# A change to a kernel

A Trainium2 kernel in raw Bass. Each change is traced through the code before it is run; then its result is given, and at the end why.

## The inputs

From the reference program:

~~~python
kernel_name = 'mk_seq_postln_d2_jaxref_r8_7d7fcf'
~~~

The reference program's inputs, by name, type and shape:

~~~text
L0_attn_x: float32 [8, 256, 128]
L0_attn_Wq: float32 [128, 128]
L0_attn_bq: float32 [128]
L0_attn_Wk: float32 [128, 128]
L0_attn_bk: float32 [128]
L0_attn_Wv: float32 [128, 128]
L0_attn_bv: float32 [128]
L0_attn_Wo: float32 [128, 128]
L0_attn_bo: float32 [128]
L0_ffn_Ws: float32 [128, 8]
L0_ffn_bs: float32 [8]
L0_ffn_W1: float32 [8, 128, 512]
L0_ffn_b1: float32 [8, 512]
L0_ffn_W2: float32 [8, 512, 128]
L0_ffn_b2: float32 [8, 128]
L1_attn_Wq: float32 [128, 128]
L1_attn_bq: float32 [128]
L1_attn_Wl: float32 [128, 32]
L1_attn_bl: float32 [32]
L1_attn_Wk: float32 [32, 128]
L1_attn_bk: float32 [128]
L1_attn_Wv: float32 [32, 128]
L1_attn_bv: float32 [128]
L1_attn_Wo: float32 [128, 128]
L1_attn_bo: float32 [128]
L1_ffn_keys: float32 [16, 128]
L1_ffn_w1: float32 [16, 512, 128]
L1_ffn_b1: float32 [16, 512]
L1_ffn_w2: float32 [16, 128, 512]
L1_ffn_b2: float32 [16, 128]
L1_ffn_rw: float32 [16, 128]
L1_ffn_rb: float32 [16]
~~~

## The kernel

This version passes the check below. Parts that the changes do not touch are left out, as marked.

~~~python
from contextlib import ExitStack
import numpy as np
import concourse.bass as bass
from concourse import mybir
F32 = mybir.dt.float32
F16 = mybir.dt.float16
BF16 = mybir.dt.bfloat16
I32 = mybir.dt.int32
ALU = mybir.AluOpType
ACT = mybir.ActivationFunctionType
AX = mybir.AxisListType
P = 128
TOK = 2048
NT = TOK // P
L = 256
NB = TOK // L
H = 16
HD = 8
HP = 32
NJ = H // 4
NROW = 3 * HD
MUNIT = 64.0
SCALE = float(np.float32(1.0) / np.sqrt(np.float32(HD)))
# ... lines 24 to 37 left out
EARLY = 12
TURN = [(0, 4), (4, 8), (8, 12), (12, 14), (14, 16)]
WB, W2AT = F, F + NF
WROW = W2AT + F
FIRST, LAST = -6, 4
# ... lines 43 to 52 stand in the diff
        def sb(name, shape, dt=F32):
            return ctx.enter_context(nc.sbuf_tensor(name, shape, dt))
        def sem(name):
            return ctx.enter_context(nc.semaphore(name))
        ident = sb("ident", [P, P])
        ident_h = sb("ident_h", [P, P], F16)
# ... lines 59 to 69 left out
        wo = [sb("wo0", [P, P]), sb("wo1", [P, P])]
        bo = [sb("bo0", [P, P]), sb("bo1", [P, P])]
        XB = sb("XB", [P, NT, P])
# ... lines 73 to 85 left out
        X = sb("X", [P, NT, P])
        XT = sb("XT", [P, TOK])
        Y = sb("Y", [P, NT, P])
        stats = sb("stats", [P, NT, 6])
# ... lines 90 to 99 left out
        aug = [sb(f"aug{i}", [P, 2, 2 * H, HP], F16) for i in range(2)]
# ... lines 101 to 103 left out
        QT2 = sb("QT2", [P, NJ, L], F16)
        mx = sb("mx", [P, 2, H])
        mneg = sb("mneg", [P, 2, H])
        prob = sb("prob", [P, 8, 2, L])
        OT = sb("OT", [P, 2, 2, L])
        rden = sb("rden", [P, 2, 16])
        on = sb("on", [P, 2, H, HD])
        oxT = sb("oxT", [P, L])
# ... lines 112 to 143 left out
        part = [flat[:, int(a):int(b)] for a, b in zip(cuts[:-1], cuts[1:])]
# ... lines 145 to 162 left out
        before = sb("before", [P, P], BF16)
# ... lines 164 to 190 left out
        bank = [ctx.enter_context(nc.psum_tensor(f"bank{i}", [P, 512], F32)) for i in range(8)]
        half = [b[:, :].bitcast(F16) for b in bank]
        S1B, STB, OTB, M5, M6, M7 = (0, 1), (2, 3), 4, 5, 6, 7
        consts_in = sem("consts_in")
        weights_in = sem("weights_in")
# ... lines 196 to 206 left out
        split_step = sem("split_step")
        aug_ready = sem("aug_ready")
# ... lines 209 to 213 left out
        kb_dve = sem("kb_dve")
        bias_step = sem("bias_step")
        rows_ready = sem("rows_ready")
        xb_ready = sem("xb_ready")
        s1_done = sem("s1_done")
        s1_used = sem("s1_used")
        m_step = sem("m_step")
        m_ready = sem("m_ready")
        tq2_done = sem("tq2_done")
        tq2_ready = sem("tq2_ready")
        st_done = sem("st_done")
        exp_done = sem("exp_done")
        av_done = sem("av_done")
# ... lines 227 to 229 left out
        on_ready = sem("on_ready")
        ox_done = sem("ox_done")
        ox_ready = sem("ox_ready")
        pj_done = sem("pj_done")
        y_ready = sem("y_ready")
        batch_stats = sem("batch_stats")
# ... lines 236 to 305 left out
        N_FIRST, N_CONST, N_WEIGHT = 3, 18, 15
        def qk_of(lay, par):
            return (qk, rt1)[par] if lay == 1 else qk
        def st_bank(b, v):
            return bank[(STB + S1B)[v % 4] if last_batch(b) else STB[v % 2]]
# ... lines 311 to 545 left out
        def _(pool):
# ... lines 547 to 571 left out
            def scale(n):
# ... lines 573 to 610 left out
            def pool_slots(lay, j, s):
# ... lines 612 to 616 left out
                if is_tile(lay, j - 4):
# ... lines 618 to 625 left out
                    elif 4 <= j - 4 < NJT[0] - 2:
                        nc.gpsimd.indirect_dma_start(sums_d[sum_buffer(j - 4)], to, slot, None,
                                                     compute_op=ALU.add).then_inc(here, 16)
                    else:
                        nc.gpsimd.indirect_dma_start(sums_d[sum_buffer(j - 4)], to, slot, None).then_inc(here, 16)
            def place_of_each_choice(n):
# ... lines 632 to 634 left out
                nc.gpsimd.tensor_scalar(cum[0][:, at, Z:Z + E1],
                                        selz[:, 1:1 + E1 * NT].rearrange("p (e t) -> p t e", t=NT)[:, at, :], float(TOK),
                                        None, ALU.mult).then_inc(rank_step, 1)
                for r in range(4):
                    a, sh = r % 2, 1 << r
                    pool.wait_ge(rank_step, 6 * n + r + 1)
                    nc.gpsimd.tensor_tensor(cum[1 - a][:, at, Z:Z + E1], cum[a][:, at, Z:Z + E1],
                                            cum[a][:, at, Z - sh:Z + E1 - sh], ALU.add).then_inc(rank_step, 1)
                pool.wait_ge(rank_step, 6 * n + 5)
                nc.gpsimd.tensor_tensor(dest[:, at, :], cum[0][:, at, Z:Z + E1],
                                        row_base[:, at].unsqueeze(2).to_broadcast([P, m, E1]),
                                        ALU.add).then_inc(rank_step, 1)
            pool.wait_ge(first_in, 16 * N_FIRST)
            for lay in range(2):
                if lay == 0:
# ... lines 650 to 652 left out
                    pool.wait_ge(weights_in, 16 * N_WEIGHT)
# ... lines 654 to 672 left out
                if lay == 1:
                    tail_squares(1, EARLY, NT)
                    pool.wait_ge(consts_in, 16 * N_CONST)
# ... lines 676 to 681 left out
        def _(pe):
            def s1(lay, i, par, u):
                g = i + NB * lay
                qt, j, qp = u // 8, (u % 8) // 2, u % 2
                if u == 0:
                    pe.wait_ge(tq_ready, g + 1)
                if u in (0, 4):
                    pe.wait_ge(kb_act, 2 * g + u // 4 + 1)
                    pe.wait_ge(kb_dve, 2 * g + u // 4 + 1)
                if not (isinstance(i, int) and g == 0 and u < 2):
                    pe.wait_ge(s1_used, 16 * g + u - 1)
                nc.tensor.matmul(bank[S1B[u % 2]][:, :], QT[par][:, j, P * qt:P * qt + P],
                                 KB[par][:, j, 2 * qp:2 * qp + 2, :], start=True, stop=True).then_inc(s1_done, 1)
            def st(lay, b, par, v):
                g = b + NB * lay
                j, q = v // 4, v % 4
                if v in (0, 8):
                    pe.wait_ge(tq2_ready, 2 * g + v // 8 + 1)
                if last_batch(b) and v in (2, 3):
                    pe.wait_ge(s1_used, 16 * g + 16)
                elif last_batch(b) and v > 3:
                    pe.wait_ge(exp_done, 16 * g + v - 3)
                elif not (isinstance(b, int) and g == 0 and v < 2):
                    pe.wait_ge(exp_done, 16 * g + v - 1)
                for kt in range(2):
                    last = nc.tensor.matmul(st_bank(b, v)[:, L * kt:L * kt + L],
                                            KB[par][:, j, q, P * kt:P * kt + P], QT2[:, j, :],
                                            start=True, stop=True)
                last.then_inc(st_done, 1)
            def av(lay, b, par, j, kt):
                g = b + NB * lay
                if kt == 0:
# ... lines 714 to 719 left out
                    pe.wait_ge(exp_done, 16 * g + 4 * j + 4)
                for q in range(4):
                    last = nc.tensor.matmul(bank[OTB][HP * q:HP * q + HP, L * (j % 2):L * (j % 2) + L],
                                            vaug[par][:, kt, 4 * j + q, :], prob[:, (4 * j + q) % 8, kt, :],
                                            start=(kt == 0), stop=(kt == 1))
                if kt == 1:
                    last.then_inc(av_done, 1)
# ... lines 727 to 799 stand in the diff
                return xr[:, par, at:at + n]
            def xr_wait(lay, b, par):
                if not (isinstance(b, int) and b < 2):
                    pe.wait_ge(xr_ready[par], 8 * (b - par) + 8 * (NB - 2) * lay)
            def m5_read(b, g):
                if not (isinstance(b, int) and b < 2):
                    pe.wait_ge(tq_ready, g - 1)
                    if not (isinstance(b, int) and b <= 2):
                        pe.wait_ge(tq2_ready, 2 * (g - 2))
            def front_latent(lay, b, par):
                g = b + NB * lay
                xr_wait(lay, b, par)
                m5_read(b, g)
                nc.tensor.matmul(latent_bank(b)[:, 0:L], wl1[:, :], stream(b, par, 0, L), start=True,
                                 stop=True).then_inc(lat_done, 1)
            def front_proj(lay, b, par, t):
# ... lines 816 to 840 left out
            def query_transposes(lay, b, par):
                g = b + NB * lay
                pe.wait_ge(aug_ready, g + 1)
                if not (isinstance(b, int) and b in (0, NB - 1)):
                    pe.wait_ge(qkv_ready, 2 * g + 4)
                for j in range(NJ):
                    for t in range(2):
                        last = nc.tensor.transpose(half[M5][:, L * j + P * t:L * j + P * t + P],
                                                   aug[par][:, t, 4 * j:4 * j + 4, :], ident_h[:, :])
                last.then_inc(tq_done, 1)
            def key_transposes(lay, b, par):
                g = b + NB * lay
                if not (isinstance(b, int) and b == 0):
                    pe.wait_ge(kb_act, 2 * g)
                    pe.wait_ge(kb_dve, 2 * g)
                for j in range(NJ):
                    for t in range(2):
                        last = nc.tensor.transpose(half[M6][:, L * j + P * t:L * j + P * t + P],
                                                   aug[par][:, t, H + 4 * j:H + 4 * j + 4, :], ident_h[:, :])
                last.then_inc(tk_done, 1)
            def tail_turn(lay, n):
# ... lines 862 to 866 left out
                elif n < 3:
# ... lines 868 to 884 left out
            def tail_turns(lay, i, u):
                if i == NB:
# ... lines 887 to 890 left out
                    if u == 7:
                        pe.wait_ge(tq2_ready, 2 * (NB - 1 + NB * lay) + 2)
# ... lines 893 to 964 left out
            def pe_slots(lay, j, s):
                k = j + NJT[0] * lay
                if is_tile(lay, j + 2):
# ... lines 968 to 970 left out
                    nc.tensor.transpose(slot_bank(0, q), xg[:, q, 0:P], ident[:, :]).then_inc(tp_done, 1)
# ... lines 972 to 1009 left out
            for lay in range(2):
                if lay == 0:
# ... lines 1012 to 1022 left out
                    query_transposes(lay, 0, 0)
                    key_transposes(lay, 0, 0)
                else:
                    join_turn(0)
                    pe.wait_ge(join_xt, 1)
                    front_latent(lay, 0, 0)
                    pe.wait_ge(bias_step, 14)
                    for t in range(2):
                        front_query(0, 0, t)
                    pe.wait_ge(lat_ready, 1)
                    for t in range(2):
                        front_latent_product(0, t)
                    front_latent(lay, 1, 1)
# ... lines 1036 to 1054 stand in the diff
                    pe.wait_ge(prob_ready, 2)
                    nc.tensor.transpose(bank[4][:, 0:P], pr0, ident[:, :]).then_inc(prob_turned, 1)
                    for it in range(NBITS // 2):
                        pe.wait_ge(cnt_ready, it + 1)
                        nc.tensor.matmul(bank[6][:, 0:3], same_col[:, :], cnt[:, 0:3], start=True,
                                         stop=True).then_inc(count_done, 1)
                    pe.wait_ge(thr_ready, 1)
                    nc.tensor.transpose(bank[4][:, 0:P], thr_wide[:, :], ident[:, :]).then_inc(thr_turned, 1)
# ... lines 1063 to 1070 left out
                    last.then_inc(rank_done, 1)
                slot_table(lay)
                pe.wait_ge(w_in, 48 * (E0 + E1 * lay))
                slot_steps(lay, pe, lambda j, s: pe_slots(lay, j, s))
                if lay == 1:
# ... lines 1076 to 1130 stand in the diff
                if not (isinstance(b, int) and g == 0):
                    act.wait_ge(bt_done, 2 * g + pair - 1)
                nc.scalar.copy(OT[:, pair, :, :], bank[OTB][:, :]).then_inc(ot_ready, 1)
            def lat_evac(b):
                act.wait_ge(lat_done, b + 1)
                if not isinstance(b, int) or b > 0:
                    act.wait_ge(proj_done, 2 * (b + NB))
                nc.scalar.activation(latT[0:LAT, :], latent_bank(b)[0:LAT, 0:L], ACT.Identity,
                                     bias=bl1[:, 0:1]).then_inc(lat_ready, 1)
            def keys_evac(lay, b, par, pair):
                g = b + NB * lay
                act.wait_ge(tk_done, g + 1)
                if not (isinstance(b, int) and g < 2):
                    act.wait_ge(st_done, 16 * (g - 2) + 8 * pair + 8)
                for q in range(2):
                    rows, js = slice(HP * q, HP * q + HP), slice(2 * pair, 2 * pair + 2)
                    last = nc.scalar.copy(KB[par][rows, js, q, :],
                                          half[M6][rows, 2 * L * pair:2 * L * pair + 2 * L].rearrange(
                                              "p (j k) -> p j k", j=2))
                last.then_inc(kb_act, 1)
            def front_evac(lay, b, par, t):
                g = b + NB * lay
                if t == 0 and lay == 0 and not (isinstance(b, int) and g == 0):
                    act.wait_ge(rope_step, 7 * g - 1)
                if t == 0 and lay == 1:
                    act.wait_ge(aug_ready, g - 1)
                if t == 0 and not (isinstance(b, int) and g < 2):
                    act.wait_ge(vaug_ready, g - 1)
                act.wait_ge(proj_done, 2 * g + t + 1)
                nc.scalar.copy(qk_of(lay, par)[:, t, :], proj_bank(b, t)[:, 0:2 * P])
                nc.scalar.copy(vraw[par][:, t, :], proj_bank(b, t)[:, 2 * P:3 * P]).then_inc(qkv_ready, 1)
# ... lines 1162 to 1166 left out
            def join_normalise(n):
                if n < 4:
                    act.wait_ge(neg_ready, 2 * n + 2)
                else:
                    act.wait_ge(shift_ready, n - 3)
                for t in range(4 * (n % 4) + join_by_vector(n), 4 * (n % 4) + 4):
                    last = nc.scalar.activation(X[:, t, :], Y[:, t, :], ACT.Identity, bias=nmr[:, t:t + 1],
                                                scale=rstd[:, t:t + 1])
                last.then_inc(join_act, 1)
            def join_evac(c):
                act.wait_ge(join_turned, c + 1)
                nc.scalar.copy(XT[:, CH * c:CH * c + CH], bank[M7][:, :]).then_inc(join_xt, 1)
            def gates_evac(lay, E):
                for c in range(4):
                    act.wait_ge(gt_done, c + 1)
                    nc.scalar.copy(gateT[0:E, CH * c:CH * c + CH], bank[c][0:E, :]).then_inc(gt_ready, 1)
            def act_slots(lay, j, s):
                k = j + NJT[0] * lay
                if is_tile(lay, j + 2):
# ... lines 1186 to 1188 left out
                    nc.scalar.copy(xsT[:, q, :], bank[q % 2][:, 0:P]).then_inc(xsT_ready, 1)
# ... lines 1190 to 1198 left out
                if is_tile(lay, j - 3):
# ... lines 1200 to 1203 left out
                    nc.scalar.activation(yo[:, q, :], bank[6 + q % 2][:, 0:P], ACT.Copy,
                                         scale=gcol[:, (s - 3) % 8:(s - 3) % 8 + 1]).then_inc(yo_ready, 1)
# ... lines 1206 to 1209 left out
            for lay in range(2):
                if lay == 0:
# ... lines 1212 to 1215 left out
                    keys_evac(lay, 0, 0, 0)
                    keys_evac(lay, 0, 0, 1)
                else:
                    table_for(ACT.Exp)
                    act.wait_ge(weights_in, 16 * N_WEIGHT)
                    join_normalise(0)
                    join_evac(0)
                    lat_evac(0)
                    front_evac(lay, 0, 0, 0)
                    front_evac(lay, 0, 0, 1)
                    lat_evac(1)
                    join_normalise(1)
                    keys_evac(lay, 0, 0, 0)
# ... lines 1229 to 1244 stand in the diff
                    nc.scalar.activation(prob_of[lay][:, at, :], lg[:, at, 0:E], ACT.Exp).then_inc(lexp_ready, 1)
                if lay == 0:
                    act.wait_ge(prob_ready, 2)
                    nc.scalar.copy(gate[:, :, 0:E0], prob_of[0]).then_inc(gate_ready, 1)
# ... lines 1249 to 1252 left out
                if lay == 1:
# ... lines 1254 to 1256 left out
                    for n in range(5, 8):
                        root(n)
                        join_normalise(n - 1)
                    join_normalise(7)
        @block.vector
        def _(dve):
            steps = [0]
            def step(ins):
# ... lines 1265 to 1312 stand in the diff
                if not (isinstance(b, int) and g < 2):
                    dve.wait_ge(st_done, 16 * (g - 2) + 8 * pair + 8)
                for q in range(2, 4):
                    rows, js = slice(HP * q, HP * q + HP), slice(2 * pair, 2 * pair + 2)
                    last = nc.vector.tensor_copy(KB[par][rows, js, q, :],
                                                 half[M6][rows, 2 * L * pair:2 * L * pair + 2 * L].rearrange(
                                                     "p (j k) -> p j k", j=2))
                last.then_inc(kb_dve, 1)
            def q_evac(lay, b, par):
                g = b + NB * lay
                dve.wait_ge(tq_done, g + 1)
                if not (isinstance(b, int) and g < 2):
                    dve.wait_ge(s1_done, 16 * (g - 1))
                nc.vector.tensor_copy(QT[par][:, :, :], half[M5]).then_inc(tq_ready, 1)
            def norm(lay, b, pair):
                g = b + NB * lay
                dve.wait_ge(bt_done, 2 * g + pair + 1)
                o = bank[M7][:, :].rearrange("p (h x) -> p h x", x=HP)
                nc.vector.reciprocal(rden[:, pair, :], o[:, :, HD]).then_inc(rden_ready, 1)
                dve.wait_ge(rden_ready, 2 * g + pair + 1)
                if not (isinstance(b, int) and g == 0):
                    dve.wait_ge(ox_done, g)
                for t in range(2):
                    last = nc.vector.tensor_tensor(on[:, t, 8 * pair:8 * pair + 8, :], o[:, 8 * t:8 * t + 8, 0:HD],
                                                   rden[:, pair, 8 * t:8 * t + 8].unsqueeze(2).to_broadcast([P, 8, HD]),
                                                   ALU.mult)
                last.then_inc(on_ready, 1)
            def tail_variance(lay, n):
                t0, t1 = norm_tiles(n)
                dve.wait_ge(batch_stats, NB * lay + NB - 2 + n)
# ... lines 1343 to 1356 left out
            def tail_before(lay, i, u):
                if i == NB and u == 0:
                    tail_variance(lay, 0)
                    tail_scale(lay, 0)
                    if lay == 1:
                        dve.wait_ge(ksq_done, 1)
                        nc.vector.tensor_tensor(br1[:, :], rb[:, :], bank[M6][:, 0:E1], ALU.subtract).then_inc(br_ready, 1)
                if i == NB and u == 7:
                    tail_evac(lay, 0)
                if i == NB + 1 and u == 4:
                    tail_evac(lay, 3)
            def tail_after(lay, i, u):
# ... lines 1369 to 1400 left out
            def join_normalise(n):
                t0 = 4 * (n % 4)
                if n < 4:
                    dve.wait_ge(scale_ready, join_group(n) + 1)
                for t in range(t0, t0 + join_by_vector(n)):
                    last = nc.vector.tensor_scalar(X[:, t, :], Y[:, t, :], mv[:, t, 0:1], rstd[:, t:t + 1],
                                                   ALU.subtract, ALU.mult)
                last.then_inc(join_dve, 1)
            def bc(ap, m, E):
                return ap.unsqueeze(2).to_broadcast([P, m, E])
            def soft_logits(n):
# ... lines 1412 to 1417 left out
                nc.vector.tensor_tensor(lgv, lgv, bc(col[:, at], m, E0), ALU.subtract).then_inc(lsh_ready, 1)
# ... lines 1419 to 1575 left out
            def count_tiles():
# ... lines 1577 to 1585 left out
                nc.vector.tensor_scalar(n_slice[:, n], n_slice[:, n], 4.0, None, ALU.mult).then_inc(count_ready, 1)
            def slot_table(lay):
# ... lines 1588 to 1592 left out
                if lay == 0:
# ... lines 1594 to 1597 left out
                    nc.vector.tensor_tensor(lom[:, 0, 0:J], lo[:, 0:1].to_broadcast([P, J]), tile_at[:, 0:J],
                                            ALU.subtract).then_inc(ej_ready, 1)
# ... lines 1600 to 1618 left out
            def dve_slots(lay, j, s):
                k = j + NJT[0] * lay
                if is_tile(lay, j + 4):
                    q, at = s % 2, bass.ds(j + 4, 1)
                    dve.wait_ge(list_done, k + 5)
                    nc.vector.tensor_scalar(hit[:, q, :], bank[4 + q][:, 0:P], slot_at[:, at], bank[4 + q][:, P:P + 1],
                                            ALU.is_le, ALU.add, accum_out=tok[:, q, :]).then_inc(lstep, 1)
# ... lines 1626 to 1628 left out
                    else:
                        done = NJT[0] + 2 * (j + 4)
                        dve.wait_ge(lstep, done + 1)
                        nc.vector.scalar_tensor_tensor(out=tpad[:, q, :], in0=tok[:, q, :], scalar=float(DUMMY),
                                                       in1=pcol[:, s % 4:s % 4 + 1], op0=ALU.is_ge,
                                                       op1=ALU.mult).then_inc(lstep, 1)
                        dve.wait_ge(lstep, done + 2)
                        nc.vector.tensor_tensor(idx_g[:, s % 4:s % 4 + 1], tok[:, q, :], tpad[:, q, :],
                                                ALU.add).then_inc(idx_ready, 1)
# ... lines 1638 to 1644 left out
                if is_tile(lay, j + 2):
# ... lines 1646 to 1652 left out
                    nc.vector.tensor_copy(gcol[:, q8:q8 + 1], xg[:, q, bass.ds(e + P, 1)]).then_inc(gcol_ready, 1)
# ... lines 1654 to 1664 left out
            def bias_split(at, done):
# ... lines 1666 to 1670 left out
                for r in range(1, 3):
                    out = bsplit[0:3, :] if r == 2 else brest
                    bias_next(nc.vector.scalar_tensor_tensor(out=out[:, at], in0=bpart[r][:, at], scalar=ident[0:3, r:r + 1],
                                                             in1=brest[:, at], op0=ALU.mult, op1=ALU.add), done + 5 + r)
            dve.wait_ge(rows_ready, 1)
            dve.wait_ge(bias_in, 32)
            bias_split(slice(0, 3 * P), 0)
            dve.wait_ge(first_in, 16 * N_FIRST)
            dve.wait_ge(zeroed, 2)
            for lay in range(2):
                if lay == 0:
                    rope(dve, lay, 0, 0)
                    build_aug(dve, lay, 0, 0)
# ... lines 1684 to 1706 stand in the diff
                    select_second_layer()
                slot_table(lay)
                slot_steps(lay, dve, lambda j, s: dve_slots(lay, j, s))
                if lay == 0:
# ... lines 1711 to 1713 left out
def shape_constants():
    inv = (np.float32(1.0) / np.float32(10000.0) ** (np.arange(0, HD, 2, dtype=np.float32) / np.float32(HD))).astype(np.float32)
    ang = np.arange(L, dtype=np.float32)[:, None] * inv[None, :]
    cos, sin = np.cos(ang).astype(np.float32), np.sin(ang).astype(np.float32)
    lay = lambda a: np.ascontiguousarray(a.reshape(2, P, HD).transpose(1, 0, 2))
# ... lines 1719 to 1784 left out
    for par in range(3):
# ... lines 1786 to 1791 left out
~~~

## The check

Each version is built for the chip and then run in the instruction-level simulator with its race detector on. The run must end, and the outputs must be finite and agree with the reference within bounds. A version can fail by a data race, a semaphore race, a deadlock, NaN or inf, wrong values, a read of memory that it has not written, or a refusal by the build. The simulator fills memory that was never written with NaN and refuses most reads of bytes that still belong to an earlier tile.

## Change 1, to the kernel above

~~~diff
--- before.py
+++ after.py
@@ -43,10 +43,11 @@
 PADT = 4
 NBITS = 30
 def soft_units(u):
-    return {2: [0], 3: [1], 4: [2], 5: [3], 6: [4], 7: [5, 6], 8: [7], 9: [8], 10: [9], 11: [10, 11],
-            12: [12], 13: [13], 14: [14], 15: [15]}.get(u, [])
+    return {2: [0, 1], 3: [2], 4: [3], 5: [4], 6: [5], 7: [6], 8: [7], 9: [8], 10: [9], 12: [10, 11],
+            14: [12], 15: [13]}.get(u, [])
 def soft_units_alone(u):
-    return soft_units(2) + soft_units(3) if u == 1 else soft_units(u + 2) if u > 1 else []
+    return {1: [0, 1], 2: [2], 3: [3], 4: [4], 5: [5, 6], 6: [7], 7: [8], 8: [9], 9: [10, 11], 10: [12], 11: [13],
+            12: [14], 13: [15]}.get(u, [])
 def program(nc, d):
     ctx = ExitStack()
     with ctx:
@@ -727,73 +728,123 @@
             def bt(lay, b, pair):
                 g = b + NB * lay
                 pe.wait_ge(ot_ready, 2 * g + pair + 1)
+                if pair == 0 and g > 0:
+                    pe.wait_ge(y_ready, g)
+                if pair == 1:
+                    pe.wait_ge(on_ready, 2 * g + 1)
                 for t in range(2):
                     for jj in range(2):
                         at = P * (2 * t + jj)
                         last = nc.tensor.transpose(bank[M7][:, at:at + P], OT[:, pair, jj, P * t:P * t + P], ident[:, :])
                 last.then_inc(bt_done, 1)
-            def pe_iteration(lay, i, par, mx_on, soft_on, front_on, tail_on):
-                g = i + NB * lay
+            def max_transposes(lay, i, nxt):
+                pe.wait_ge(m_ready, i + NB * lay)
+                for j in range(NJ):
+                    for t in range(2):
+                        last = nc.tensor.transpose(half[M5][:, L * j + P * t:L * j + P * t + P],
+                                                   aug[nxt][:, t, 4 * j:4 * j + 4, :], ident_h[:, :])
+                    if j % 2:
+                        last.then_inc(tq2_done, 1)
+            def out_transposes(lay, b):
+                pe.wait_ge(on_ready, 2 * (b + NB * lay) + 2)
+                for t in range(2):
+                    last = nc.tensor.transpose(bank[M7][:, P * t:P * t + P], on[:, t, :, :], ident[:, :])
+                last.then_inc(ox_done, 1)
+            def out_product(lay, b):
+                pe.wait_ge(ox_ready, b + NB * lay + 1)
+                for t in range(2):
+                    last = nc.tensor.matmul(bank[M7][:, P * t:P * t + P], oxT[:, P * t:P * t + P], wo[lay][:, :],
+                                            start=True, stop=True)
+                last.then_inc(pj_done, 1)
+            def pe_iteration(lay, i, par, soft_on, front_on, tail_on):
                 nxt = 1 - par
+                joined = lay == 1 and i == 0
+                proj_on = i < NB - 2
+                late = 4 if joined else 0
+                if tail_on:
+                    st(lay, i - 2, par, 14)
+                    st(lay, i - 2, par, 15)
+                    bt(lay, i - 2, 0)
                 for u in range(16):
-                    if mx_on:
-                        s1(lay, i, par, u)
-                    if u < 2 and tail_on:
-                        av(lay, i - 2, par, 3, u)
+                    s1(lay, i, par, u)
                     if u == 1 and soft_on:
-                        pe.wait_ge(m_ready, g)
-                        for j in range(NJ):
-                            for t in range(2):
-                                last = nc.tensor.transpose(half[M5][:, L * j + P * t:L * j + P * t + P],
-                                                           aug[nxt][:, t, 4 * j:4 * j + 4, :], ident_h[:, :])
-                            if j % 2:
-                                last.then_inc(tq2_done, 1)
-                    if soft_on:
-                        for v in soft_units(u) if mx_on else soft_units_alone(u):
-                            st(lay, i - 1, nxt, v)
-                    joined = lay == 1 and isinstance(i, int) and i == 0
+                        max_transposes(lay, i, nxt)
+                    if u == 1 and tail_on:
+                        av(lay, i - 2, par, 2, 1)
+                        av(lay, i - 2, par, 3, 0)
+                    if u == 3 and tail_on:
+                        av(lay, i - 2, par, 3, 1)
                     if joined and u == 0:
                         front_proj(lay, 1, 1, 1)
                     if joined and u in (1, 3, 5):
                         join_turn(1 + u // 2)
-                    late = 4 if joined else 0
-                    if front_on and not (isinstance(i, int) and i > NB - 3):
-                        if u == 2 + late and lay == 1:
-                            front_latent(lay, i + 2, par)
-                        if u == 3 + lay + late:
-                            front_proj(lay, i + 2, par, 0)
-                        if u == 5 + lay + late:
-                            front_proj(lay, i + 2, par, 1)
-                    if u == 3 and tail_on:
-                        pe.wait_ge(on_ready, 2 * (g - 2) + 1)
+                    if u == 3 + late and proj_on and lay == 1:
+                        front_latent(lay, i + 2, par)
+                    if u == 5 + late and proj_on:
+                        front_proj(lay, i + 2, par, 0)
+                    if u == 5 and tail_on:
                         bt(lay, i - 2, 1)
-                    if u == 6 and tail_on:
-                        pe.wait_ge(on_ready, 2 * (g - 2) + 2)
-                        for t in range(2):
-                            last = nc.tensor.transpose(bank[M7][:, P * t:P * t + P], on[:, t, :, :], ident[:, :])
-                        last.then_inc(ox_done, 1)
-                    if u == 9 and tail_on:
-                        pe.wait_ge(ox_ready, g - 1)
-                        for t in range(2):
-                            last = nc.tensor.matmul(bank[M7][:, P * t:P * t + P], oxT[:, P * t:P * t + P], wo[lay][:, :],
-                                                    start=True, stop=True)
-                        last.then_inc(pj_done, 1)
-                    if isinstance(i, int) and i >= NB:
-                        tail_turns(lay, i, u)
-                    if u in (7, 8) and soft_on:
-                        av(lay, i - 1, nxt, 0, u - 7)
-                    if u in (10, 11) and soft_on:
-                        av(lay, i - 1, nxt, 1, u - 10)
-                    if u == 12 and front_on:
-                        query_transposes(lay, i + 1, nxt)
+                    if u in (7, 9) and soft_on:
+                        av(lay, i - 1, nxt, 0, u // 9)
+                    if u == 10 and tail_on:
+                        out_transposes(lay, i - 2)
+                    if u == 11 and soft_on:
+                        av(lay, i - 1, nxt, 1, 0)
                     if u == 13 and front_on:
                         key_transposes(lay, i + 1, nxt)
-                    if u == 14 and soft_on:
-                        if tail_on:
-                            pe.wait_ge(y_ready, g - 1)
+                    if u == 13 and soft_on:
+                        av(lay, i - 1, nxt, 1, 1)
+                    if u == 15 and tail_on:
+                        out_product(lay, i - 2)
+                    if u == 15 and front_on:
+                        query_transposes(lay, i + 1, nxt)
+                    if soft_on:
+                        for v in soft_units(u):
+                            st(lay, i - 1, nxt, v)
+                    if u == 12 and proj_on:
+                        front_proj(lay, i + 2, par, 1)
+                    if u == 15 and soft_on:
+                        av(lay, i - 1, nxt, 2, 0)
+            def pe_last_soft(lay):
+                i, par, nxt = NB, 0, 1
+                st(lay, i - 2, par, 14)
+                st(lay, i - 2, par, 15)
+                bt(lay, i - 2, 0)
+                for u in range(16):
+                    if u == 1:
+                        max_transposes(lay, i, nxt)
+                        av(lay, i - 2, par, 2, 1)
+                        av(lay, i - 2, par, 3, 0)
+                        av(lay, i - 2, par, 3, 1)
+                    for v in soft_units_alone(u):
+                        st(lay, i - 1, nxt, v)
+                    if u == 3:
+                        bt(lay, i - 2, 1)
+                    if u == 6:
+                        out_transposes(lay, i - 2)
+                    if u == 9:
+                        out_product(lay, i - 2)
+                    tail_turns(lay, i, u)
+                    if u in (7, 8):
+                        av(lay, i - 1, nxt, 0, u - 7)
+                    if u in (10, 11):
+                        av(lay, i - 1, nxt, 1, u - 10)
+                    if u == 14:
                         bt(lay, i - 1, 0)
-                    if u in (14, 15) and soft_on:
+                    if u in (14, 15):
                         av(lay, i - 1, nxt, 2, u - 14)
+            def pe_last_tail(lay):
+                i, par = NB + 1, 1
+                for u in range(10):
+                    if u < 2:
+                        av(lay, i - 2, par, 3, u)
+                    if u == 3:
+                        bt(lay, i - 2, 1)
+                    if u == 6:
+                        out_transposes(lay, i - 2)
+                    if u == 9:
+                        out_product(lay, i - 2)
+                    tail_turns(lay, i, u)
             def stream(b, par, at, n):
                 if isinstance(b, int) and b < 2:
                     return XT[:, b * L + at:b * L + at + n]
@@ -1036,19 +1087,13 @@
                     query_transposes(lay, 0, 0)
                     key_transposes(lay, 0, 0)
                     front_proj(lay, 1, 1, 0)
-                pe_iteration(lay, 0, 0, True, False, True, False)
-                pe_iteration(lay, 1, 1, True, True, True, False)
-                if lay == 0:
-                    pe.wait_ge(weights_in, 16 * N_WEIGHT)
-                    pe.wait_ge(consts_in, 16 * N_CONST)
-                with pe.Fori(1, NB // 2 - 1) as ih:
-                    i = 2 * ih
-                    pe_iteration(lay, i, 0, True, True, True, True)
-                    pe_iteration(lay, i + 1, 1, True, True, True, True)
-                pe_iteration(lay, NB - 2, 0, True, True, True, True)
-                pe_iteration(lay, NB - 1, 1, True, True, False, True)
-                pe_iteration(lay, NB, 0, False, True, False, True)
-                pe_iteration(lay, NB + 1, 1, False, False, False, True)
+                for i in range(NB):
+                    if i == 2 and lay == 0:
+                        pe.wait_ge(weights_in, 16 * N_WEIGHT)
+                        pe.wait_ge(consts_in, 16 * N_CONST)
+                    pe_iteration(lay, i, i % 2, i > 0, i < NB - 1, i > 1)
+                pe_last_soft(lay)
+                pe_last_tail(lay)
                 tail_turn(lay, 4)
                 tail_logits(lay, 4)
                 if lay == 0:
@@ -1076,55 +1121,77 @@
                     gate_bias(lay, E1)
         @block.scalar
         def _(act):
-            def act_iteration(lay, i, par, mx_on, soft_on, front_on, tail_on):
+            def exps(lay, b, units):
+                g = b + NB * lay
+                for v in units:
+                    act.wait_ge(st_done, 16 * g + v + 1)
+                    if v % 4 == 0 and (g > 0 or v >= 8):
+                        act.wait_ge(av_done, 4 * g + v // 4 - 1)
+                    nc.scalar.activation(prob[:, v % 8, :, :], st_bank(b, v)[:, :], ACT.Exp,
+                                         scale=SCALE).then_inc(exp_done, 1)
+            def max_queries(lay, i):
                 g = i + NB * lay
+                for part in range(2):
+                    act.wait_ge(tq2_done, 2 * g)
+                    if part == 0 and g > 1:
+                        act.wait_ge(st_done, 16 * (g - 1))
+                    at = slice(2 * part, 2 * part + 2)
+                    nc.scalar.copy(QT2[:, at, :], half[M5][:, 2 * L * part:2 * L * part + 2 * L])\
+                        .then_inc(tq2_ready, 1)
+            def out_evac(lay, b):
+                act.wait_ge(ox_done, b + NB * lay + 1)
+                nc.scalar.copy(oxT[:, :], bank[M7][:, 0:L]).then_inc(ox_ready, 1)
+            def act_iteration(lay, i, par, soft_on, front_on, tail_on):
                 nxt = 1 - par
-                for u in range(16):
-                    if u == 1 and soft_on:
-                        for part in range(2):
-                            act.wait_ge(tq2_done, 2 * g)
-                            if part == 0 and not (isinstance(i, int) and g == 1):
-                                act.wait_ge(st_done, 16 * (g - 1))
-                            at = slice(2 * part, 2 * part + 2)
-                            nc.scalar.copy(QT2[:, at, :], half[M5][:, 2 * L * part:2 * L * part + 2 * L])\
-                                .then_inc(tq2_ready, 1)
-                    if soft_on:
-                        for v in soft_units(u):
-                            gb = g - 1
-                            act.wait_ge(st_done, 16 * gb + v + 1)
-                            if v % 4 == 0 and not (isinstance(i, int) and gb == 0 and v < 8):
-                                act.wait_ge(av_done, 4 * gb + v // 4 - 1)
-                            nc.scalar.activation(prob[:, v % 8, :, :], st_bank(i - 1, v)[:, :], ACT.Exp,
-                                                 scale=SCALE).then_inc(exp_done, 1)
-                    if u == 1 and tail_on:
-                        ot_evac(lay, i - 2, 1)
-                    joined = lay == 1 and isinstance(i, int) and i == 0
-                    if joined and u == 0:
-                        front_evac(lay, 1, 1, 1)
-                    if joined and u == 1:
-                        join_evac(1)
-                    if joined and u == 3:
-                        join_evac(2)
-                        join_normalise(3)
-                    if joined and u == 5:
-                        join_evac(3)
-                    late = 4 if joined else 0
-                    proj_on = front_on and not (isinstance(i, int) and i > NB - 3)
-                    if u == 2 + late and proj_on and lay == 1:
-                        lat_evac(i + 2)
-                    if proj_on and u == 3 + lay + late:
-                        front_evac(lay, i + 2, par, 0)
-                    if proj_on and u == 5 + lay + late:
-                        front_evac(lay, i + 2, par, 1)
-                    if u == 7 and tail_on:
-                        act.wait_ge(ox_done, g - 1)
-                        nc.scalar.copy(oxT[:, :], bank[M7][:, 0:L]).then_inc(ox_ready, 1)
-                    if u == 12 and soft_on:
-                        ot_evac(lay, i - 1, 0)
-                    if u == 14 and front_on:
-                        keys_evac(lay, i + 1, nxt, 0)
+                joined = lay == 1 and i == 0
+                proj_on = i < NB - 2
+                if tail_on:
+                    exps(lay, i - 2, (14, 15))
+                if joined:
+                    front_evac(lay, 1, 1, 1)
+                    join_evac(1)
+                    join_evac(2)
+                    join_normalise(3)
+                    join_evac(3)
+                elif i > 0:
+                    keys_evac(lay, i, par, 1)
+                if soft_on:
+                    max_queries(lay, i)
+                    exps(lay, i - 1, (0, 1))
+                if tail_on:
+                    ot_evac(lay, i - 2, 1)
+                if proj_on and lay == 1:
+                    lat_evac(i + 2)
+                if soft_on:
+                    exps(lay, i - 1, range(2, 8))
+                if proj_on:
+                    front_evac(lay, i + 2, par, 0)
+                if soft_on:
+                    exps(lay, i - 1, (8, 9))
+                if tail_on:
+                    out_evac(lay, i - 2)
+                if soft_on:
+                    exps(lay, i - 1, (10, 11))
+                if proj_on:
+                    front_evac(lay, i + 2, par, 1)
                 if front_on:
-                    keys_evac(lay, i + 1, nxt, 1)
+                    keys_evac(lay, i + 1, nxt, 0)
+                if soft_on:
+                    ot_evac(lay, i - 1, 0)
+                    exps(lay, i - 1, (12, 13))
+            def act_last(lay):
+                i = NB
+                exps(lay, i - 2, (14, 15))
+                max_queries(lay, i)
+                exps(lay, i - 1, (0, 1))
+                ot_evac(lay, i - 2, 1)
+                exps(lay, i - 1, range(2, 9))
+                out_evac(lay, i - 2)
+                exps(lay, i - 1, range(9, 14))
+                ot_evac(lay, i - 1, 0)
+                exps(lay, i - 1, (14, 15))
+                ot_evac(lay, i - 1, 1)
+                out_evac(lay, i - 1)
             def ot_evac(lay, b, pair):
                 g = b + NB * lay
                 act.wait_ge(av_done, 4 * g + 2 * pair + 2)
@@ -1229,16 +1296,9 @@
                     keys_evac(lay, 0, 0, 1)
                     front_evac(lay, 1, 1, 0)
                     join_normalise(2)
-                act_iteration(lay, 0, 0, True, False, True, False)
-                act_iteration(lay, 1, 1, True, True, True, False)
-                with act.Fori(1, NB // 2 - 1) as ih:
-                    i = 2 * ih
-                    act_iteration(lay, i, 0, True, True, True, True)
-                    act_iteration(lay, i + 1, 1, True, True, True, True)
-                act_iteration(lay, NB - 2, 0, True, True, True, True)
-                act_iteration(lay, NB - 1, 1, True, True, False, True)
-                act_iteration(lay, NB, 0, False, True, False, True)
-                act_iteration(lay, NB + 1, 1, False, False, False, True)
+                for i in range(NB):
+                    act_iteration(lay, i, i % 2, i > 0, i < NB - 1, i > 1)
+                act_last(lay)
                 E = (E0, E1)[lay]
                 for n, at in enumerate((slice(0, EARLY), slice(EARLY, NT))):
                     act.wait_ge(lsh_ready, 2 * lay + n + 1)
@@ -1265,48 +1325,61 @@
                 steps[0] += 1
                 ins.then_inc(rstep, 1)
                 dve.wait_ge(rstep, steps[0])
-            def dve_iteration(lay, i, par, mx_on, soft_on, front_on, tail_on):
+            def output_added(lay, b):
+                dve.wait_ge(pj_done, b + NB * lay + 1)
+                at = slice(2 * b, 2 * b + 2)
+                nc.vector.tensor_tensor(Y[:, at, :], bank[M7][:, 0:2 * P].rearrange("p (t c) -> p t c", t=2),
+                                        XB[:, at, :], ALU.add).then_inc(y_ready, 1)
+            def output_statistics(lay, b):
+                dve.wait_ge(y_ready, b + NB * lay + 1)
+                for t in range(2):
+                    last = nc.vector.bn_stats(stats[:, 2 * b + t, :], Y[:, 2 * b + t, :])
+                last.then_inc(batch_stats, 1)
+            def dve_iteration(lay, i, par, front_on, tail_on):
                 g = i + NB * lay
                 nxt = 1 - par
                 for u in range(16):
-                    if mx_on:
-                        qt, h = u // 8, 2 * (u % 8)
-                        dve.wait_ge(s1_done, 16 * g + u + 1)
-                        m_at = mx[:, qt, h:h + 2]
-                        nc.vector.tensor_reduce(m_at, bank[S1B[u % 2]][:, :].rearrange("p (j k) -> p j k", j=2), AX.X,
-                                                ALU.max).then_inc(s1_used, 1)
-                    if isinstance(i, int) and i >= NB:
-                        tail_before(lay, i, u)
-                    if u == 4 and tail_on:
+                    qt, h = u // 8, 2 * (u % 8)
+                    dve.wait_ge(s1_done, 16 * g + u + 1)
+                    nc.vector.tensor_reduce(mx[:, qt, h:h + 2],
+                                            bank[S1B[u % 2]][:, :].rearrange("p (j k) -> p j k", j=2), AX.X,
+                                            ALU.max).then_inc(s1_used, 1)
+                    if u == 1 and tail_on:
+                        norm(lay, i - 2, 0)
+                    if u == 7 and tail_on:
                         norm(lay, i - 2, 1)
-                    if u == 10 and tail_on:
-                        dve.wait_ge(pj_done, g - 1)
-                        at = bass.ds(2 * (i - 2), 2)
-                        nc.vector.tensor_tensor(Y[:, at, :], bank[M7][:, 0:2 * P].rearrange("p (t c) -> p t c", t=2),
-                                                XB[:, at, :], ALU.add).then_inc(y_ready, 1)
+                    if u == 11 and i > 2:
+                        output_statistics(lay, i - 3)
                     if u == 13 and front_on:
+                        keys_evac(lay, i + 1, nxt, 0)
+                    if u == 15 and front_on:
                         q_evac(lay, i + 1, nxt)
-                    if u == 11 and tail_on:
-                        dve.wait_ge(y_ready, g - 1)
-                        for t in range(2):
-                            last = nc.vector.bn_stats(stats[:, bass.ds(2 * (i - 2) + t, 1), :], Y[:, bass.ds(2 * (i - 2) + t, 1), :])
-                        last.then_inc(batch_stats, 1)
-                    if isinstance(i, int) and i >= NB:
-                        tail_after(lay, i, u)
-                    if u == 14 and front_on:
-                        keys_evac(lay, i + 1, nxt, 0)
-                    if u == 15 and soft_on:
-                        norm(lay, i - 1, 0)
-                if mx_on:
-                    dve.wait_ge(s1_used, 16 * g + 16)
-                    nc.vector.tensor_scalar(mneg[:, :, :], mx[:, :, :], -1.0 / MUNIT, None, ALU.mult).then_inc(m_step, 1)
-                    dve.wait_ge(m_step, 2 * g + 1)
-                    nc.vector.tensor_copy(aug[par][:, :, 0:H, NROW], mneg[:, :, :]).then_inc(m_step, 1)
-                    dve.wait_ge(m_step, 2 * g + 2)
-                    nc.vector.tensor_tensor(aug[par][:, :, 0:H, NROW + 1], mneg[:, :, :], aug[par][:, :, 0:H, NROW],
-                                            ALU.subtract).then_inc(m_ready, 1)
+                    if u == 15 and tail_on:
+                        output_added(lay, i - 2)
+                dve.wait_ge(s1_used, 16 * g + 16)
+                nc.vector.tensor_scalar(mneg[:, :, :], mx[:, :, :], -1.0 / MUNIT, None, ALU.mult).then_inc(m_step, 1)
+                dve.wait_ge(m_step, 2 * g + 1)
+                nc.vector.tensor_copy(aug[par][:, :, 0:H, NROW], mneg[:, :, :]).then_inc(m_step, 1)
+                dve.wait_ge(m_step, 2 * g + 2)
+                nc.vector.tensor_tensor(aug[par][:, :, 0:H, NROW + 1], mneg[:, :, :], aug[par][:, :, 0:H, NROW],
+                                        ALU.subtract).then_inc(m_ready, 1)
                 if front_on:
                     keys_evac(lay, i + 1, nxt, 1)
+            def dve_last(lay, i):
+                if i == NB:
+                    output_statistics(lay, i - 3)
+                    norm(lay, i - 2, 0)
+                for u in range(16):
+                    tail_before(lay, i, u)
+                    if u == 4:
+                        norm(lay, i - 2, 1)
+                    if u == 10:
+                        output_added(lay, i - 2)
+                    if u == 11:
+                        output_statistics(lay, i - 2)
+                    tail_after(lay, i, u)
+                    if u == 15 and i == NB:
+                        norm(lay, i - 1, 0)
             def keys_evac(lay, b, par, pair):
                 g = b + NB * lay
                 dve.wait_ge(tk_done, g + 1)
@@ -1684,23 +1757,18 @@
                 q_evac(lay, 0, 0)
                 keys_evac(lay, 0, 0, 0)
                 keys_evac(lay, 0, 0, 1)
-                dve_iteration(lay, 0, 0, True, False, True, False)
-                dve_iteration(lay, 1, 1, True, True, True, False)
-                dve.wait_ge(xb_ready, lay + 1)
-                with dve.Fori(1, NB // 2 - 1) as ih:
-                    i = 2 * ih
-                    dve_iteration(lay, i, 0, True, True, True, True)
-                    dve_iteration(lay, i + 1, 1, True, True, True, True)
-                dve_iteration(lay, NB - 2, 0, True, True, True, True)
-                dve_iteration(lay, NB - 1, 1, True, True, False, True)
+                for i in range(NB):
+                    if i == 2:
+                        dve.wait_ge(xb_ready, lay + 1)
+                    dve_iteration(lay, i, i % 2, i < NB - 1, i > 1)
                 if lay == 0:
                     dve.wait_ge(weights_in, 16 * N_WEIGHT)
                     dve.wait_ge(consts_in, 16 * N_CONST)
                     nc.vector.tensor_tensor(ksq[:, :], keysT[:, :], keysT[:, :], ALU.mult).then_inc(wr_ready, 1)
                     nc.vector.scalar_tensor_tensor(out=wr1[:, :], in0=keysT[:, :], scalar=2.0, in1=rwT[:, :],
                                                    op0=ALU.mult, op1=ALU.add).then_inc(wr_ready, 1)
-                dve_iteration(lay, NB, 0, False, True, False, True)
-                dve_iteration(lay, NB + 1, 1, False, False, False, True)
+                dve_last(lay, NB)
+                dve_last(lay, NB + 1)
                 if lay == 0:
                     select_first_layer()
                 else:
~~~

### Trace

1. Hunks in order.
- `soft_units` and `soft_units_alone` get new unit tables.
- PE: `bt` gains waits on `y_ready` and `on_ready`. Helpers are split out (M5, M7, `oxT`). `pe_iteration` moves st 14/15 and `bt(.,0)` to the next batch's start, av(2,1), av(3,.) and the projections later, and key transposes before query transposes. Two tail functions are new.
- PE main: `Fori` becomes `range(NB)`.
- ACT: `exps`, `max_queries`, `out_evac` and `act_last` are new and `act_iteration` is rewritten, with a fixed order over QT2, `prob`, `OT`, `oxT`, KB.
- DVE: norm, output add and statistics move (M7, Y, `stats`), and `dve_last` is new.

2. Coverage of units. `soft_units` lists v 0..13. `pe_iteration` adds 14 and 15 of batch i-2. For i=1..7, batches 0..6 get 0..13, and batches 0..5 get 14/15 at i=2..7. Batch 6 gets 14/15 in `pe_last_soft`. Batch 7 gets all 16 from `soft_units_alone`. ACT: (0,1), 2..7, (8,9), (10,11), (12,13), then (14,15). `act_last` runs (0,1), 2..8, 9..13, (14,15). Each engine has 16 per batch, in ascending order, so the `st_done` and `exp_done` numbers keep their meaning.

3. Banks 2/3 at the seam. st(6,14) waits `exp_done` 16*6+13=109, so v=12's read of bank 2 is over. st(6,15) waits 110. st(7,0) waits 111, the exp of (6,14), and st(7,1) waits 112. st(7,2) goes to bank 0 and waits `s1_used` 128, the last reduce. st(7,4) returns to bank 2 and waits 16*7+1, the exp of v=0. No bank is overwritten unread.

4. Does holding st 14/15 back deadlock DVE? At the end of iteration i, DVE's `keys_evac(i+1,.,1)` waits `st_done` 16(i-1)+16. Those matmuls start PE's iteration i+1 and need `exp_done` 16(i-1)+14, which ACT gives with `exps(12,13)` at the end of its iteration i. That point needs `tk_done` (PE u=13), av(1,1) (u=13) and st 13 (u=15), none of which needs the DVE evacuation. PE then needs `kb_dve` 2(i+1)+1 at u=0, pair 0, issued at DVE u=13. Pair 1 is asked for only at u=4. The cycle does not form. The same wait keeps KB[par] from changing under st 14/15.

5. `prob` slots. v=0 waits `av_done` 4g-1 (previous group 2), supplied by av(2,1) at u=1. v=4 waits 4g, supplied by av(3,1) at u=3. v=8 waits 4g+1, from av(0,1) at u=9. v=12 waits 4g+2, from u=13. st 0/1 are issued at u=2 and st 4 at u=5. The omitted waits only for g=0, v<8 are first uses of slots. PE never needs an exp past the one these waits allow: st(10) at u=12 needs exp 8.

6. Bank 4 accumulation. av order is (0,0),(0,1),(1,0),(1,1),(2,0), then next iteration (2,1),(3,0),(3,1). `start=True` clears bits over a whole bank and quadrant, as the Trainium skill's PSUM page says. No other group starts between a kt=0 and its kt=1, even across the iteration boundary, so (2,1) adds. Lines 714 to 719, with part of av's waits, are not printed; av's order is unchanged and count based waits would still fit.

7. M7, for batch b=i-2. `bt(b,0)` waits `y_ready` g: the add of b-1 at DVE u=15, iteration i-1. `norm(b,0)` at u=1 gives `on_ready` 2g+1, and `bt(b,1)` waits for it at u=5. `norm(b,1)` at u=7 gives 2g+2, awaited by `out_transposes` at u=10. ACT's `out_evac` gives `ox_ready`, awaited by `out_product` at u=15. DVE adds after `pj_done`. Every overwrite follows a named read. For lay 1, b=0, the wait is `y_ready` 8, the whole first layer.

8. Can the new M7 chain stall? `ot_evac(i-2,1)` follows `exps(0,1)` and needs av(3,1) at u=3; bt at u=5 needs it. `out_evac` follows exps 8,9, and st 9 comes at u=10 after the transposes. DVE u=15 waits `tq_done` after PE's `out_product`; PE there waits on ACT, not on later DVE work. No loop. `on` is guarded by `ox_done` g, `OT` by `bt_done` 2g+pair-1, and `oxT` because `bt(b,0)` waits for the previous `y_ready`.

9. M5. `max_transposes` follows s1's wait on `tq_ready` g+1 at u=0. ACT copies to QT2 after `st_done` 16(g-1), all of batch i-2, now complete at the iteration's start. `front_latent` at u=3, in layer 1 only, uses `m5_read`: b=i+2 gives `tq_ready` i+9, the query copy of batch i, and, from i=1 on, `tq2_ready` 2i+16, this iteration's copies to QT2. Query transposes at u=15 wait `qkv_ready` 2g+4, both evacuations of block i+2; at b=7 there is no projection, and st(.,8) waited for `tq2_ready`'s second part.

10. Does key_transposes moving ahead lose a wait? Previously it followed query's `qkv_ready` wait. It writes M6 and waits `kb_act` and `kb_dve` 2g. If `proj_bank(b,1)` were M6, it would overwrite an unread projection. `proj_bank` is not printed, nor is `front_proj`'s body. The printed `m5_read` and the wait held by query transposes, which write M5, point to M5 for blocks 2 and up. The printed lines do not prove a fault.

11. Projection timing. `front_proj(.,1)` at u=12 follows st 10/11; ACT evacuates after exps 10/11. Part 0 is evacuated after exp 7, st 7 being at u=8. `lat_evac(i+2)` waits `proj_done` 2(b+8), all earlier blocks, so `latT` is safe. It sits after exps 0,1 and before 2, so PE's u=5 projection is served. In joined i=0, the latent runs at u=7, proj 0 at u=9 and proj 1 at u=12. ACT takes the joins first, in the order PE supplies them (u=0,1,3,5).

12. DVE statistics. Iterations 3..7 give batches 0..4, `dve_last(8)` gives 5 first, then 6 at u=11, and `dve_last(9)` gives 7. `tail_variance(0)` wants `batch_stats` 6: batches 0..5, present before `tail_before`. The index `2*b+t` reaches 15, within NT.

13. Tails. In `pe_last_soft`, exp 8 needs av(0,1) at u=8 and `out_product` at u=9 needs `out_evac` after exp 8: ordered. `bt(7,0)` at u=14 waits `y_ready` 7, added at DVE u=10. `act_last`'s ot_evac(7,0) comes after exp 13, st 13 being at u=11, and needs nothing later. `pe_last_tail` stops at u=9. The rest of `tail_turns` is omitted, yet `tail_evac(lay, 3)` runs at u=4 and turn 4 is called separately, so nothing printed needs a later u.

14. Turning symbolic indices into integers touches the guards `b < 2`, `b <= 2`, `g < 2`, `last_batch`. For b=2..6 they give the waiting branch, `b <= 2` only from b=3 on, and 2 was an integer before too; query's exemption for 7 held already.

15. Weighing: no printed line yields a cycle, a lost guard or an interleaved accumulation. The riskiest new access is `key_transposes` before the `qkv_ready` wait, resting on an unprinted bank choice. The riskiest with printed evidence is M7's `bt(b,0)`, closed by `pe.wait_ge(y_ready, g)`. A pass is forecast; a data race is the likeliest alternative.

Verdict before the run: it passes the check (chance of passing: 76 in 100).

### Result

The version failed with a data race.

~~~text
RaceCondition: Single-core race (core 0)
READ(aug1) without proper synchronization with prior op WRITE(aug1) which is Pool instruction #31, but this READ is only synchronized with Pool instructions through #29.
Prior Instruction I-726 :  PL TensorScalarPtr out=[dt.float16@aug1_set+512:[[2048, 128], [16, 32], [1, 8]]] in=[dt.float32@rt1_set+128:[[512, 128], [8, 16], [0, 2], [1, 8]], 1] op0=AluOpType.mult reverse0=False op1=AluOpType.bypass reverse1=False apply_transpose=False is_tensor_scalar_addr=False is_scalar_tensor_tensor=False is_tensor_tensor_scan=False negate_second_output=False  update:S[split_step]++1
Current Instruction I-1632 :  PE Matmult wait:S[kb_dve]>=2 out=[dt.float16@bank6_set:[[1024, 128], [1, 128]]] in=[dt.float16@ident_h_set:[[128, 128], [1, 128]], dt.float16@aug1_set+512:[[2048, 128], [1, 128]]] start_tensor_calc=True stop_tensor_calc=True is_transpose=True tile_size=(128, 128) tile_position=(0, 0) 
~~~

## Trying a fix

The message names PE instruction I-1632, a transpose from `aug1` at offset 512 into bank 6, with `S[kb_dve]>=2` printed on it. Pool instruction #31 writes that key half of `aug1` and increments `split_step`; PE is synchronized only through #29. Offset 512 is H * HP, so the reader is `key_transposes(0, 1, 1)` at its first j and t. The only printed wait on `aug_ready` for a block stands in `query_transposes`. `key_transposes` waits for `kb_act` and `kb_dve`, which concern the previous block's M6. The old order, query at u == 12 and key at u == 13, lent it the wait. The change leaves key at u == 13 and puts query at u == 15. A repair must make the key reader wait for its own block's `aug_ready`, in the helper, which covers every call and keeps the new order. Both start-up pairs still run query first, and `max_transposes` follows `m_ready`.

~~~diff
--- before.py
+++ after.py
@@ -902,4 +902,5 @@
             def key_transposes(lay, b, par):
                 g = b + NB * lay
+                pe.wait_ge(aug_ready, g + 1)
                 if not (isinstance(b, int) and b == 0):
                     pe.wait_ge(kb_act, 2 * g)
~~~

The wait is the one that protected these reads in the passing version, with the same count, so it should cover Pool's splits of both halves. It comes two units before the same wait at u == 15; only s1, a few st, av(1,1) and `out_product` lie between, and none likely feeds the building of `aug`. The remaining risk is M6: key transposes also lost the `qkv_ready` cover, which matters if the unprinted `proj_bank` uses M6. Chance of passing: 79 in 100.

The patched version passed the check.

The run confirms the lost wait and shows no second fault, M6 included; the patched version was not run on a chip. The patch cures the race and gives up no part of the change. Two phrases need correcting. "The only printed wait on `aug_ready` for a block" holds for PE alone: ACT's `front_evac` has `act.wait_ge(aug_ready, g - 1)`. "A few st" is one, v = 12 at u = 14. That none feeds `aug` was a guess at left-out Pool lines.

## Why change 1 failed

The rule comes from the message: a read must be synchronized with the last write of those bytes. PE takes its waits in program order, so before the change the wait at the head of `query_transposes` also covered the key transposes issued after it. The lines that increment `aug_ready` are not printed.

The Trainium skill's architecture page says engines run in parallel and order themselves only by semaphores, so a chip could transpose stale key rows. Whether the timing would expose it is not run.

The trace in hindsight. Step 10 asked the right question, "Does key_transposes moving ahead lose a wait?", and then named only `qkv_ready`. The line printed just above that wait is `pe.wait_ge(aug_ready, g + 1)`. The earlier order stands in the diff: query at 12 in removed lines, keys at 13 in unchanged ones. A list of that function's waits, each matched to a buffer the moved call reads, would have shown the fault.

Step 10 looked only at M6, the destination, and not at the source `aug`. Its suspicion about `qkv_ready` and M6 was no fault that the check found: inside the iterations, the patched version still issues the key transposes before that wait. Step 15 therefore ranked the right call as riskiest for the wrong reason and was wrong to say that no printed line yields a lost guard.

To carry over. When two blocks on one engine swap places, list every wait in the block that used to run first, and check that the block that now runs first is still covered, by a wait of its own or by one taken earlier, for each buffer it reads as well as for each bank it writes.
